# A change to a kernel

A Trainium2 kernel in raw Bass. Each change is traced through the code before it is run; then its result is given, and at the end why.

## The inputs

From the reference program:

~~~python
kernel_name = 'mk_seq_preln_d1_jaxref_r8_f338ad'
_drawn_inputs = setup_inputs
def setup_inputs(seed: int=0):
    np.random.seed(seed)
    _w = jnp.asarray
    def _L0_attn_setup():
        import jax, jax.numpy as jnp
        import numpy as np
        B, S, E, H, D = (4, 256, 128, 16, 64)
        def _large_negative_number(dtype):
            return jnp.asarray(-0.7 * jnp.finfo(dtype).max, dtype=dtype)
        key = jax.random.key(seed)
        k1, k2, k3 = jax.random.split(key, 3)
        x = jax.random.normal(k1, (B, S, E), dtype=jnp.float32)
        qkv_w = jax.random.normal(k2, (E, H, 3 * D), dtype=jnp.float32) * (1.0 / np.sqrt(E))
        qkv_b = jnp.zeros((H, 3 * D), dtype=jnp.float32)
        out_w = jax.random.normal(k3, (H, D, E), dtype=jnp.float32) * (1.0 / np.sqrt(H * D))
        out_b = jnp.zeros((E,), dtype=jnp.float32)
        return {'x': x, 'qkv_w': qkv_w, 'qkv_b': qkv_b, 'out_w': out_w, 'out_b': out_b}
    _L0_attn_in = _L0_attn_setup()
    def _L0_ffn_setup():
        import jax, jax.numpy as jnp
        import numpy as np
        TOP_K = 2
        def _ffn(x, gw, uw, dw):
            return jax.nn.silu(x @ gw.T) * (x @ uw.T) @ dw.T
        key = jax.random.key(seed)
        ks = jax.random.split(key, 8)
        w = lambda k, shape: jax.random.normal(k, shape, jnp.float32) * 0.02
        return dict(x=jax.random.normal(ks[0], (4, 256, 128), jnp.float32), gate_w=w(ks[1], (8, 128)), expert_gate=w(ks[2], (8, 352, 128)), expert_up=w(ks[3], (8, 352, 128)), expert_down=w(ks[4], (8, 128, 352)), shared_gate=w(ks[5], (352, 128)), shared_up=w(ks[6], (352, 128)), shared_down=w(ks[7], (128, 352)))
    _L0_ffn_in = _L0_ffn_setup()
    _d = {'L0_attn_x': _L0_attn_in['x'], 'L0_attn_qkv_w': _L0_attn_in['qkv_w'], 'L0_attn_qkv_b': _L0_attn_in['qkv_b'], 'L0_attn_out_w': _L0_attn_in['out_w'], 'L0_attn_out_b': _L0_attn_in['out_b'], 'L0_ffn_gate_w': _L0_ffn_in['gate_w'], 'L0_ffn_expert_gate': _L0_ffn_in['expert_gate'], 'L0_ffn_expert_up': _L0_ffn_in['expert_up'], 'L0_ffn_expert_down': _L0_ffn_in['expert_down'], 'L0_ffn_shared_gate': _L0_ffn_in['shared_gate'], 'L0_ffn_shared_up': _L0_ffn_in['shared_up'], 'L0_ffn_shared_down': _L0_ffn_in['shared_down']}
    _x0 = _d['L0_attn_x']
    _d['L0_attn_x'] = jax.random.normal(jax.random.fold_in(jax.random.key(seed), 1), (1, 2048, 128), dtype=_x0.dtype)
    del _x0
    return _d
def setup_inputs(seed=0):
    import zlib
    import numpy as np
    out = dict(_drawn_inputs(seed))
    spreads = {'L0_attn_qkv_b': (0.0, 0.1), 'L0_attn_out_b': (0.0, 0.1)}
    factors = {'L0_ffn_gate_w': 8.0,
     'L0_ffn_expert_gate': 8.0,
     'L0_ffn_expert_up': 8.0,
     'L0_ffn_expert_down': 8.0,
     'L0_ffn_shared_gate': 5.962,
     'L0_ffn_shared_up': 5.923,
     'L0_ffn_shared_down': 5.963}
    for name, (base, spread) in spreads.items():
        noise = np.random.default_rng([zlib.crc32(name.encode()), seed]).standard_normal(out[name].shape)
        drawn = base * np.exp(spread * noise) if base else spread * noise
        out[name] = jnp.asarray(drawn.astype(out[name].dtype))
    for name, factor in factors.items():
        out[name] = (out[name] * factor).astype(out[name].dtype)
    return out
~~~

## The kernel

This version passes the check below. Parts that the changes do not touch are left out, as marked.

~~~python
from contextlib import ExitStack
import concourse.bass as bass
from concourse import mybir
F32, F32R = mybir.dt.float32, mybir.dt.float32r
F16, BF16, U32 = mybir.dt.float16, mybir.dt.bfloat16, mybir.dt.uint32
ALU, ACT = mybir.AluOpType, mybir.ActivationFunctionType
AX_X = mybir.AxisListType.X
P = 128
T = 2048
BLK = 512
NB = T // BLK
NT = T // P
H, D = 16, 64
PAIRS = H // 2
# ... lines 15 to 17 left out
PRING, STRING, BGRING = 5, 2, 3
# ... lines 19 to 22 left out
F, FC = 352, 3
EXPERTS = 8
SHARED = EXPERTS
STEPS = NB * FC
HRING, SRING = 3, 2
FLAG = 2
TILES = T * 2 // P + EXPERTS - 1
EARLY = (T - EXPERTS * (P - 1) + P - 1) // P
EW = 2 * 2 * F + 2 * FC * P
XRING, YRING, AHEAD = 12, 12, 2
SKIP = 8192
ROW = P + 1
# ... lines 35 to 39 left out
CHUNKS = 8
V_SLOTS = ((8, 13), (5, 12))
ATT_SLOTS = ((6, 8), (10, 12), (16, 18))
ATT_LAST = (4, 6)
LAST_HEAD = {5: [("att_t", PAIRS - 1, 0)], 6: [("att_y", PAIRS - 1, 0)], 7: [("turn", 0)],
             9: [("att_t", PAIRS - 1, 1), ("rows_t", 0)], 10: [("att_y", PAIRS - 1, 1)], 11: [("turn", 1)],
             13: [("rows_t", 1)], 15: [("att_t", PAIRS - 1, 2)], 16: [("logits", 0)], 17: [("att_y", PAIRS - 1, 2)],
             18: [("ranks", 0)], 19: [("turn", 2)]}
STAGE_SLOTS = (9, 15)
MAX_FROM, MAX_TO, SHIFT_SLOT = 4, 18, 18
SPLIT_SLOT = 5
def ends_block(n):
    b, p = GROUPS[n]
    return p == 2 * b + 1
def max_width(t, c):
    return min(BLK, P * (t + 1) - BLK * c)
# ... lines 56 to 63 left out
    for task in tasks:
# ... lines 65 to 100 left out
        slots = trial
        slots[SHIFT_SLOT].insert(0, ("shift", h + 1))
    return slots
# ... lines 104 to 110 stand in the diff
TASKS = PROLOGUE + [t for slots in SLOTS for slot in slots for t in slot] + TAIL
NUMBER = {t: k for k, t in enumerate(TASKS)}
BG_TOTAL = len(TASKS)
assert len(NUMBER) == BG_TOTAL
def wait(eng, sem, value):
    if not isinstance(value, int) or value > 0:
        eng.wait_ge(sem, value)
def layer_kernel(nc, x_t, qkv_w, qk_bias_in, v_bias, out_w, out_bias, gate_w_t, ffn_w, out_rows):
    ctx = ExitStack()
    with ctx:
# ... lines 121 to 124 left out
        def sem(name):
            return ctx.enter_context(nc.semaphore(name))
# ... lines 127 to 129 left out
        res = sb("res", [P, T], F32)
        xn_hi = sb("xn_hi", [P, T], F32R)
        xn_lo = sb("xn_lo", [P, T], F32R)
        xn = sb("xn", [P, T], F32)
# ... lines 134 to 145 left out
        rstd = sb("rstd", [P, NT], F32)
        attn = sb("attn", [P, NT, ROW], F32)
# ... lines 148 to 159 left out
        ident = sb("ident", [P, P], F32)
# ... lines 161 to 172 left out
        top_w = sb("top_w", [P, NT, 2], F32)
# ... lines 174 to 181 left out
        stats = sb("stats", [P, NT, 6], F32)
        mean_var = sb("mean_var", [P, NT, 2], F32)
# ... lines 184 to 194 left out
        tile_row = sb("tile_row", [P, TILES], U32)
        tile_expert = sb("tile_expert", [P, TILES], U32)
        place_u = sb("place_u", [P, 2, NT], U32)
        masked = [junk[:, k, :] for k in range(BGRING)]
        sq = prob[:, 0:2, :].rearrange("p a b -> p (a b)")
        pflat = prob[:, :, :].rearrange("p a b -> p (a b)")
# ... lines 201 to 207 stand in the diff
        reach = wo_flat[:, 0:P].rearrange("p (e j) -> p e j", e=EXPERTS)
        hot_slot = wo_flat[:, P:2 * P].rearrange("p (r t e) -> p r t e", r=2, e=EXPERTS)
        terms = wo_flat[:, 2 * P:2 * P + 2 * DUMP * EXPERTS].rearrange("p (k i e) -> p k i e", k=2, e=EXPERTS)
# ... lines 211 to 232 left out
        gathered = [v_words[1][:, k * ROW:(k + 1) * ROW] for k in range(XRING)]
        t_x_hi = [xn_hi[:, k * P:(k + 1) * P] for k in range(2)]
        t_x_lo = [xn_hi[:, (2 + k) * P:(3 + k) * P] for k in range(2)]
        y_rows = big[:, 0:2 * T].bitcast(F32).rearrange("p (t r d) -> p t r d", r=2, d=P)
# ... lines 237 to 239 left out
        st = psum("st", [P, STRING, 2, BLK], F32)
        bg = psum("bg", [P, BGRING, BLK], F32)
        pv = psum("pv", [P, BLK], F32)
        pv4 = pv[:, 0:4 * (D + 1)].rearrange("p (j c) -> p j c", c=D + 1)
# ... lines 244 to 249 stand in the diff
        wo_landed, wo_hi_ready, wo_lo_ready = sem("wo_landed"), sem("wo_hi_ready"), sem("wo_lo_ready")
        w_hi_ready, w_lo_ready = sem("w_hi_ready"), sem("w_lo_ready")
# ... lines 252 to 262 left out
        bg_ready, bg_drained = sem("bg_ready"), sem("bg_drained")
        qk_hi_ready, k_hi_landed = sem("qk_hi_ready"), sem("k_hi_landed")
        q_hi_landed = [sem(f"q_hi_landed{b}") for b in range(NB)]
        k_lo_landed = [sem(f"k_lo_landed{b}") for b in range(NB)]
# ... lines 267 to 269 left out
        router, router_exp = sem("router"), sem("router_exp")
        shared_landed = sem("shared_landed")
# ... lines 272 to 278 stand in the diff
        x_scattered = [sem(f"x_scattered{g}") for g in range(2)]
        x_gathered = [sem(f"x_gathered{k}") for k in range(XRING)]
        y_stored = [sem(f"y_stored{k}") for k in range(YRING)]
        t_x_ready, t_x_hi_ready, t_x_lo_ready = sem("t_x_ready"), sem("t_x_hi_ready"), sem("t_x_lo_ready")
        t_gu_ready, t_silu_done, t_h_done, t_turned = sem("t_gu_ready"), sem("t_silu_done"), sem("t_h_done"), sem("t_turned")
# ... lines 284 to 289 stand in the diff
        out_stored = sem("out_stored")
        list_consts = sem("list_consts")
        N_CONST = 5
        def columns(n):
            b, p = GROUPS[n]
            return (256 if p == 2 * b + 1 else 0), BLK
        def blk(b):
            return slice(b * BLK, (b + 1) * BLK)
        def tile(t):
            return slice(t * P, (t + 1) * P)
        def drained(task):
            return NUMBER[task] + 1
# ... lines 302 to 311 left out
        def part_shape(ap, j):
            return ap if j < 2 else ap.rearrange("p (c d) -> p c d", c=FC)
# ... lines 314 to 323 stand in the diff
        @block.sync
        def _(sp):
            def pair_weights(i):
                s = i % 2
                sp.dma_start(w_raw[s][:], qkv_w[:, 2 * i:2 * i + 2, :]).then_inc(w_landed[s], 16)
                sp.dma_start(qk_bias[s][:], qk_bias_in[i, :, :]).then_inc(w_landed[s], 16)
            for b in range(NB):
                sp.dma_start(res[:, blk(b)], x_t[:, blk(b)]).then_inc(x_landed[b], 16)
            pair_weights(0)
            sp.dma_start(wo_all[:], out_w.rearrange("(i p) e -> p i e", p=P)).then_inc(wo_landed, 16)
            sp.dma_start(vb[:], v_bias).then_inc(wo_landed, 16)
            sp.dma_start(obias[:], out_bias).then_inc(small_landed, 16)
            sp.dma_start(gate_w[:], gate_w_t).then_inc(small_landed, 16)
            pair_weights(1)
            sp.dma_start(shared_w[:], ffn_w[SHARED, :, :]).then_inc(shared_landed, 16)
            def spread_head(h):
                s = h % 2
                def copy_q_hi(b):
                    sp.wait_ge(qk_hi_ready, h * NB + b + 1)
# ... lines 343 to 345 left out
                def copy_k_lo(b):
                    sp.wait_ge(q_hi_landed[b], (h + 1) * 32)
                    sp.wait_ge(bg_drained, drained(("qk", h, b)))
# ... lines 349 to 385 left out
            for h in range(H):
                i, s = divmod(h, 2)
                if s == 0 and 0 < i < PAIRS - 1:
                    sp.wait_ge(st_ready, h * NG + 1)
# ... lines 390 to 392 left out
            def expert_weights(e):
                sp.dma_start(experts[:, e, :].bitcast(F32), part_dram[e, :, :]).then_inc(e_landed[e], 16)
            sp.wait_ge(stage_stored, 32 * len(STAGED))
            sp.wait_ge(st_ready, (H - 1) * NG + 1)
            for e in range(3):
                expert_weights(e)
            sp.wait_ge(st_ready, H * NG)
            for e in range(3, EXPERTS):
                expert_weights(e)
            for i in range(TILES):
                if i == 0:
                    sp.wait_ge(table_ready, 1)
                    sp.wait_ge(x_scattered[0], 16 * NT)
                if i == EARLY:
                    sp.wait_ge(table_ready, 2)
                    sp.wait_ge(x_scattered[1], 16 * NT)
                if i >= XRING:
                    j = i - XRING
                    sp.wait_ge(y_stored[j % YRING], 16 * (j // YRING + 1))
                row = sp.value_load(tile_row[0:1, i:i + 1], min_val=0, max_val=CAP_ROWS - P)
                sp.dma_start(gathered[i % XRING], row_dram[bass.ds(row, P), :]).then_inc(x_gathered[i % XRING], 16)
            for k in range(YRING):
                sp.wait_ge(y_stored[k], 16 * len(range(k, TILES, YRING)))
            for c in range(CHUNKS):
# ... lines 417 to 422 stand in the diff
        @block.gpsimd
        def _(pool):
            nc.gpsimd.memset(ones_mean[:], 1.0 / P).then_inc(ones_ready, 1)
            nc.gpsimd.memset(ident[:], 0.0).then_inc(pool_self, 1)
            pool.wait_ge(pool_self, 1)
            nc.gpsimd.affine_select(out=ident[:], in_=ident[:], compare_op=ALU.not_equal, fill=1.0, base=0,
# ... lines 429 to 525 left out
        def _(act):
# ... lines 527 to 544 left out
            def second_copy(b):
                rows_done(act, b)
                t = slice(4 * b, 4 * b + 4)
                nc.scalar.copy(second[:, t, 0:P], attn[:, t, 0:P]).then_inc(second_ready, 1)
# ... lines 549 to 557 left out
            def split_pair_weights(i):
                act.wait_ge(w_landed[i % 2], (i // 2 + 1) * 32)
                nc.scalar.copy(w_hi[i % 2], w_raw[i % 2][:, :, 0:2 * D]).then_inc(w_hi_ready, 1)
            def split_out_weights(i):
                act.wait_ge(wo_landed, 32)
                nc.scalar.copy(wo_hi[i % 2], wo_all[:, i, :]).then_inc(wo_hi_ready, 1)
            def exps(h, n):
# ... lines 565 to 567 left out
                wait(act, p_used, G - PRING + 1)
# ... lines 569 to 574 left out
            nc.scalar.copy(ident_b[:], ident[:]).then_inc(consts, 1)
            act.wait_ge(masks_ready, 2)
            nc.scalar.copy(mask_cols_b[:], mask_cols[:]).then_inc(consts, 1)
# ... lines 578 to 582 left out
            for h in range(H):
                i, s = divmod(h, 2)
                for n in range(NG):
                    exps(h, n)
                    if n in STAGE_SLOTS and 0 <= 2 * (h - STAGE_FROM) < len(STAGED):
                        stage_high(2 * (h - STAGE_FROM) + STAGE_SLOTS.index(n))
                    if n == SPLIT_SLOT and s == 0 and i + 1 < PAIRS:
# ... lines 590 to 599 stand in the diff
            silu_of(0)
            second_copy(0)
            silu_of(1)
# ... lines 603 to 625 stand in the diff
                nc.scalar.copy(t_h_hi[i % 2], bg[:, i % 2, 0:FC * P]).then_inc(t_h_hi_ready, 1)
            def tile_y_low(i):
# ... lines 628 to 634 stand in the diff
                if i < TILES:
                    act.wait_ge(t_gu_ready, i + 1)
                    nc.scalar.activation(t_silu[i % 2], st[:, i % 2, 0, 0:F], ACT.Silu).then_inc(t_silu_done, 1)
                if 1 <= i <= TILES:
                    tile_h_hi(i - 1)
                if i + AHEAD < TILES:
                    tile_x_hi(i + AHEAD)
# ... lines 642 to 647 stand in the diff
                dve.wait_ge(ln_spread, b + 1)
                nc.vector.tensor_tensor(xn[:, blk(b)], xn[:, blk(b)], mean_bank[b], ALU.mult).then_inc(xn_ready, 1)
                if b:
# ... lines 651 to 655 left out
            def first_norm():
# ... lines 657 to 666 left out
                normal(NB - 1)
                low_part(NB - 1)
            steps = [0]
            def own(ins):
# ... lines 671 to 677 stand in the diff
                own(nc.vector.tensor_scalar(variance, mean_var[:, t, 1], EPS, None, ALU.add))
                own(nc.vector.tensor_scalar(halved.bitcast(U32), variance.bitcast(U32), 1, None, ALU.logical_shift_right))
                own(nc.vector.tensor_copy(copy, halved.bitcast(U32)))
                own(nc.vector.tensor_scalar(newton[:, 0, 0:n].bitcast(U32), copy, -1.0, float(RSQRT_SEED),
                                            ALU.mult, ALU.add))
                own(nc.vector.tensor_scalar(var_half[:, 0:n], variance, -0.5, None, ALU.mult))
                y, square = newton[:, 0, 0:n], halved
                for k, constant in enumerate(RSQRT_STEPS):
                    other = y
                    if scratch is not None:
                        other = copy
                        own(nc.vector.tensor_copy(copy, y))
                    own(nc.vector.tensor_tensor(square, other, y, ALU.mult))
                    own(nc.vector.tensor_tensor(square, square, var_half[:, 0:n], ALU.mult))
                    out = newton[:, 1, 0:n] if k == 0 else rstd[:, t]
                    last = nc.vector.scalar_tensor_tensor(out=out, in0=square, scalar=constant, in1=y, op0=ALU.add,
# ... lines 694 to 699 stand in the diff
                for t in range(4 * b, 4 * b + 4):
                    last = nc.vector.tensor_scalar(out[:, t, 0:P], source[:, tile(t % 4)], mean_var[:, t, 0:1],
                                                   rstd[:, t:t + 1], ALU.subtract, ALU.mult)
                return last
            def router_top(g, bank):
                t = tiles_of(g)
                logits = bank[:, 0:8 * EXPERTS].rearrange("p (t e) -> p t e", e=EXPERTS)
# ... lines 707 to 726 left out
                nc.vector.tensor_tensor(lg[:, t, 0:EXPERTS], logits, top[:, t, 0:1].broadcast_to([P, 8, EXPERTS]),
                                        ALU.subtract).then_inc(bg_drained, 1)
# ... lines 729 to 777 left out
            def early_tiles():
                tiles_counted(0, ALU.is_ge, 1)
                own(nc.vector.tensor_scalar(step, n_tiles, -float(P), float(T), ALU.mult, ALU.add))
                running_ends()
# ... lines 782 to 796 left out
            def background_task(task):
                k = NUMBER[task]
                bank = bg[:, k % BGRING]
# ... lines 800 to 811 left out
                elif task[0] == "v":
# ... lines 813 to 816 left out
                    nc.vector.tensor_tensor(v_quad(i % 2, q, D + 1, VW), quad, v_quad(i % 2, q, 0, D), ALU.subtract
                                            ).then_inc(bg_drained, 1)
                elif task[0] == "max":
                    h, t, c = task[1:]
                    width = max_width(t, c)
                    if c == t // 4:
                        nc.vector.tensor_tensor_reduce(
                            masked[k % BGRING][:, 0:width], bank[:, 0:width], mask_wide[:, BLK - width:BLK], 1.0,
                            -3.0e38, ALU.add, ALU.max, row_max[:, t, c:c + 1]).then_inc(bg_drained, 1)
                    else:
                        nc.vector.tensor_reduce(row_max[:, t, c:c + 1], bank, AX_X, ALU.max).then_inc(bg_drained, 1)
                    if (t, c) == (NT - 1, NB - 1):
                        dve.wait_ge(bg_drained, k + 1)
                        nc.vector.tensor_reduce(neg_max[:], row_max[:], AX_X, ALU.max, negate=True
                                                ).then_inc(neg_max_ready, 1)
                elif task[0] == "shift":
                    wait(dve, shift_landed, task[1] * 16)
                    nc.vector.tensor_copy(shift_row[:], bank[0:NT, 0:P]).then_inc(bg_drained, 1)
                elif task[0] == "att_t":
                    i, b = task[1:]
                    if i == PAIRS - 1:
                        nc.vector.tensor_copy(att_whole, bank).then_inc(bg_drained, 1)
                        return
                    nc.vector.tensor_copy(att_hi, bank).then_inc(att_hi_ready, 1)
                    dve.wait_ge(att_hi_ready, i * NB + b + 1)
                    nc.vector.tensor_tensor(att_lo, bank, att_hi, ALU.subtract).then_inc(bg_drained, 1)
# ... lines 843 to 873 stand in the diff
                elif task[0] == "logits":
                    router_top(task[1], bank)
                elif task[0] == "ranks":
                    places(task[1], bank)
            def normalise(h, n):
# ... lines 879 to 883 left out
                nc.vector.tensor_tensor(attn[:, 4 * b:4 * b + 4, s * D:(s + 1) * D], pv4[:, :, 0:D],
                                        rden[:, B % 2].broadcast_to([P, 4, D]), ALU.mult).then_inc(attn_ready, 1)
# ... lines 886 to 890 left out
            nc.vector.tensor_tensor(res_bias[:], pv[:, 256:257], obias[:], ALU.add).then_inc(res_bias_ready, 1)
# ... lines 892 to 896 left out
            for h in range(H):
                for n in range(NG):
# ... lines 899 to 903 left out
                    if h == 1 and n == 0:
                        dve.wait_ge(list_consts, 5)
                        nc.vector.tensor_copy(attn[:, :, P:P + 1].bitcast(U32), ids[:, 0]).then_inc(ids_ready, 1)
                    if h == H - 1 and n == 3:
                        nc.vector.tensor_copy(second[:, :, P:P + 1].bitcast(U32), ids[:, 1]).then_inc(ids_ready, 1)
            normalise(H - 1, NG - 1)
            def hidden(q):
                dve.wait_ge(silu_done, q + 1)
                wait(dve, down_done, q - HRING + 1)
                nc.vector.tensor_tensor(h32[q % HRING], silu[q % SRING], st[:, q % 2, 1, :], ALU.mult
                                        ).then_inc(h_ready, 1)
# ... lines 915 to 932 stand in the diff
            background_task(("ranks", 1))
            hidden(7)
# ... lines 935 to 948 stand in the diff
                nc.vector.tensor_tensor(t_h_lo[i % 2], bg[:, i % 2, 0:FC * P], t_h_hi[i % 2], ALU.subtract
                                        ).then_inc(t_h_lo_ready, 1)
            def tile_y(i):
                dve.wait_ge(t_y_low_ready, i + 1)
                wait(dve, y_stored[i % YRING], 16 * (i // YRING))
# ... lines 954 to 959 stand in the diff
                    nc.vector.tensor_tensor(t_h32[i % 2], t_silu[i % 2], st[:, i % 2, 1, 0:F], ALU.mult
                                            ).then_inc(t_h_done, 1)
                if 1 <= i <= TILES:
                    tile_h_lo(i - 1)
                if i + AHEAD < TILES:
                    tile_x_lo(i + AHEAD)
                if i >= 2:
                    tile_y(i - 2)
                if i == 2:
                    table(EARLY, TILES - EARLY)
# ... lines 970 to 986 stand in the diff
                nc.tensor.matmul(out, w_hi_ap, x_hi_ap, start=start, stop=False, skip_group_check=skip)
                nc.tensor.matmul(out, w_hi_ap, x_lo_ap, start=False, stop=False, skip_group_check=skip)
                return nc.tensor.matmul(out, w_lo_ap, x_hi_ap, start=False, stop=stop, skip_group_check=skip)
            def first_norm():
                for b in range(NB):
# ... lines 992 to 994 left out
                for b in range(NB):
                    pe.wait_ge(ln_sq, b + 1)
                    for t in range(4):
                        mm = nc.tensor.matmul(y_bank[b][:, t:t + 1], sq[:, tile(4 * b + t)], ones_mean[:, 0:1],
                                              start=True, stop=True)
                    mm.then_inc(ln_var, 1)
                for b in range(NB):
                    pe.wait_ge(ln_rstd, b + 1)
                    for t in range(4 * b, 4 * b + 4):
                        mm = nc.tensor.matmul(mean_bank[b][:, tile(t % 4)], rstd[:, t:t + 1].broadcast_to([P, P]),
                                              ident[:], start=True, stop=True)
                    mm.then_inc(ln_spread, 1)
            def background_task(task):
                k = NUMBER[task]
                bank = bg[:, k % BGRING]
                wait(pe, bg_drained, k - BGRING + 1)
                if task[0] == "qk":
# ... lines 1012 to 1015 left out
                    mm3(bank, w_hi[ws][:, s], w_lo[ws][:, s], xn_hi[:, blk(b)], xn_lo[:, blk(b)], True, True
                        ).then_inc(bg_ready, 1)
                elif task[0] == "v":
                    i, q = task[1:]
                    pe.wait_ge(w_landed[i % 2], (i // 2 + 1) * 32)
                    for r in range(4):
                        mm = nc.tensor.matmul(bank[:, tile(r)], xn[:, tile(4 * q + r)], w_raw[i % 2][:, :, 2 * D:3 * D],
                                              start=True, stop=True)
                    mm.then_inc(bg_ready, 1)
                elif task[0] == "max":
# ... lines 1026 to 1031 left out
                    mm = nc.tensor.matmul(bank[:, 0:width], q_hihi[s][:, tile(t)],
                                          k_lohi[s][:, c * BLK:c * BLK + width], start=True, stop=True)
                    mm.then_inc(bg_ready, 1)
                elif task[0] == "shift":
                    pe.wait_ge(neg_max_ready, task[1] + 1)
                    nc.tensor.transpose(bank[0:NT, 0:P], neg_max[:], ident[:]).then_inc(bg_ready, 1)
                elif task[0] == "att_t":
                    i, b = task[1:]
                    pe.wait_ge(attn_ready, (i * 2 + 1) * NB + b + 1)
                    for r in range(4):
                        mm = nc.tensor.transpose(bank[:, tile(r)], attn[:, 4 * b + r, 0:P], ident[:])
                    mm.then_inc(bg_ready, 1)
                elif task[0] == "att_y":
                    i, b = task[1:]
                    pe.wait_ge(bg_drained, drained(("att_t", i, b)))
                    if i == PAIRS - 1:
                        nc.tensor.matmul(bank, wo_all[:, i, :], att_whole, start=True, stop=True).then_inc(bg_ready, 1)
                        return
                    pe.wait_ge(wo_lo_ready, i + 1)
# ... lines 1051 to 1057 stand in the diff
                    for t in range(4):
                        mm = nc.tensor.transpose(bank[:, tile(t)], res[:, tile(4 * b + t)], ident[:])
                    mm.then_inc(bg_ready, 1)
                elif task[0] == "rows_t":
                    b = task[1]
                    rows_done(pe, b)
                    for t in range(4):
                        mm = nc.tensor.transpose(bank[:, tile(t)], attn[:, 4 * b + t, 0:P], ident[:])
                    mm.then_inc(bg_ready, 1)
                elif task[0] == "logits":
                    g = task[1]
                    pe.wait_ge(bg_drained, drained(("rows_t", 2 * g + 1)))
                    for t in range(8):
                        mm = nc.tensor.matmul(bank[:, t * EXPERTS:(t + 1) * EXPERTS], xn[:, tile(8 * g + t)], gate_w[:],
                                              start=True, stop=True)
                    mm.then_inc(bg_ready, 1)
                elif task[0] == "ranks":
# ... lines 1075 to 1078 left out
                    ranks = bank[:, 0:8 * EXPERTS].rearrange("p (t e) -> p t e", e=EXPERTS)
                    nc.tensor.matmul(ranks, tri[:], chosen[:, t], start=True, stop=False, skip_group_check=True)
                    if g:
                        nc.tensor.matmul(ranks, ones[:], chosen_sum[:, 0:1].broadcast_to([P, 8, EXPERTS]),
                                         start=False, stop=False, skip_group_check=True)
                    for k in range(7):
                        nc.tensor.matmul(ranks[:, k + 1:8], ones[:], chosen[:, 8 * g + k:8 * g + k + 1].broadcast_to(
# ... lines 1086 to 1097 stand in the diff
                lo, hi = columns(n)
                if k == 0:
                    wait(pe, exp_done, G - STRING + 1)
# ... lines 1101 to 1110 left out
                mm = nc.tensor.matmul(out, k_hi_one[s][0:D + 1, tile(kt)], q_lo_shift[s][0:D + 1, q],
                                      start=False, stop=not diagonal)
                if k == 1 and not diagonal:
                    mm.then_inc(st_ready, 1)
            def masks(n):
# ... lines 1116 to 1118 left out
                for k in range(2):
                    j = 2 * p + k - 4 * b
                    mm = nc.tensor.matmul(st[:, n % STRING, k, tile(j)], ident_b[:], mask_cols_b[:],
                                          start=False, stop=True)
                mm.then_inc(st_ready, 1)
            def p_times_v(h, n, k):
# ... lines 1125 to 1134 left out
                for j in range(max(0, kt - 4 * b), 4):
# ... lines 1136 to 1141 left out
                    mm = nc.tensor.matmul(out, p_lo[:, n % PRING, cols], v[:, 0:D + 1],
# ... lines 1143 to 1148 left out
            for i in range(PAIRS):
                mm = nc.tensor.matmul(pv[:, 256:257], wo_all[:, i, :], vb[:, i:i + 1],
# ... lines 1151 to 1178 left out
            def down(q):
                b, c = divmod(q, FC)
                pe.wait_ge(h_ready, q + 1)
                if c == 0:
                    wait(pe, shared_summed, b)
                    pe.wait_ge(attn_ready, H * NB)
                nc.tensor.matmul(pv[:, :], shared_w[:, (2 * FC + c) * P:(2 * FC + c + 1) * P], h32[q % HRING], start=(c == 0),
                                 stop=(c == FC - 1)).then_inc(down_done, 1)
            def gate_up_shared(q):
# ... lines 1188 to 1190 left out
                wait(pe, h_ready, q - 1)
                if c == 0:
                    pe.wait_ge(bg_drained, drained(("rows_t", b)))
# ... lines 1194 to 1200 left out
            background_task(("att_y", PAIRS - 1, 3))
            gate_up_shared(2)
            background_task(("turn", 3))
            down(0)
            gate_up_shared(3)
# ... lines 1206 to 1213 stand in the diff
            background_task(("logits", 1))
            down(5)
            gate_up_shared(6)
# ... lines 1217 to 1239 stand in the diff
                if i < 2:
                    pe.wait_ge(h_ready, STEPS)
                w_hi_e = gu_hi[:, bass.ds(e, 1), :].rearrange("p o c -> p (o c)")
                w_lo_e = gu_lo[:, bass.ds(e, 1), :].rearrange("p o c -> p (o c)")
                g, u = st[:, i % 2, 0, 0:F], st[:, i % 2, 1, 0:F]
# ... lines 1245 to 1249 left out
                nc.tensor.matmul(u, t_x_lo[i % 2], w_hi_e[:, F:2 * F], start=False, stop=True).then_inc(t_gu_ready, 1)
            def turn_hidden(i):
                pe.wait_ge(t_h_done, i + 1)
                wait(pe, t_h_lo_ready, i - 1)
                if i < 2:
                    pe.wait_ge(bg_drained, BG_TOTAL)
                for c in range(FC):
                    k = min(P, F - c * P)
                    mm = nc.tensor.transpose(bg[0:k, i % 2, tile(c)], t_h32[i % 2][:, c * P:c * P + k], ident[:])
                mm.then_inc(t_turned, 1)
            def tile_down(i, e):
                pe.wait_ge(t_h_lo_ready, i + 1)
                wait(pe, t_y_ready, i)
                both = down_parts[:, bass.ds(e, 1), :, :, :].rearrange("p o c k d -> p (o c k d)")
                for c in range(FC):
                    k = min(P, F - c * P)
                    nc.tensor.matmul(t_y_bank, t_h_hi[i % 2][0:k, tile(c)], both[0:k, 2 * c * P:2 * (c + 1) * P],
                                     start=(c == 0), stop=False, skip_group_check=True)
                for c in range(FC):
                    k = min(P, F - c * P)
                    mm = nc.tensor.matmul(t_y_bank[:, 0:P], t_h_lo[i % 2][0:k, tile(c)],
# ... lines 1271 to 1284 stand in the diff
                if 1 <= i <= TILES:
                    turn_hidden(i - 1)
                if i + AHEAD == EARLY:
                    pe.wait_ge(table_ready, 2)
                if i + AHEAD < TILES:
                    expert[i + AHEAD] = pe.value_load(tile_expert[0:1, i + AHEAD:i + AHEAD + 1], min_val=0,
                                                      max_val=EXPERTS - 1)
# ... lines 1292 to 1297 stand in the diff
    import numpy as np
    import concourse.bacc as bacc
    from concourse.bass_utils import run_bass_kernel_spmd
    def rows(*parts):
# ... lines 1302 to 1331 left out
~~~

## The check

Each version is built for the chip and then run in the instruction-level simulator with its race detector on. The run must end, and the outputs must be finite and agree with the reference within bounds. A version can fail by a data race, a semaphore race, a deadlock, NaN or inf, wrong values, a read of memory that it has not written, or a refusal by the build. The simulator fills memory that was never written with NaN and refuses most reads of bytes that still belong to an earlier tile.

## Change 1, to the kernel above

~~~diff
--- before.py
+++ after.py
@@ -104,7 +104,7 @@
 PROLOGUE = [("qk", 0, b) for b in range(NB)]
 PROLOGUE += [("v", 0, q) for q in range(4)] + max_tasks(0) + [("shift", 0)]
 TAIL = [("att_t", PAIRS - 1, 3), ("att_y", PAIRS - 1, 3), ("turn", 3), ("rows_t", 2), ("rows_t", 3), ("logits", 1),
-        ("ranks", 1), ("base", 0), ("base", 1), ("base", 2), ("base", 3)]
+        ("ranks", 1)]
 STAGED = [(e, j) for e in range(EXPERTS) for j in range(3)]
 STAGE_FROM = 1
 SLOTS = [background(h) for h in range(H)]
@@ -201,7 +201,7 @@
         v_words = [v[:].bitcast(F32) for v in v_flat]
         low_words = p_lo[:, :, :].rearrange("p a b -> p (a b)").bitcast(F32)
         high_words = p_hi[:, :, :].rearrange("p a b -> p (a b)").bitcast(F32)
-        att_whole, x_rows = xn[:, 3 * BLK:4 * BLK], xn[:, 2 * BLK:3 * BLK]
+        att_whole = xn[:, 3 * BLK:4 * BLK]
         second = v_words[0][:, 0:NT * ROW].rearrange("p (t c) -> p t c", c=ROW)
         wo_flat = wo_all[:, :, :].rearrange("p i e -> p (i e)")
         wr_flat = [w[:, :, :].rearrange("p s c -> p (s c)") for w in w_raw]
@@ -244,6 +244,10 @@
         mean_bank = [st[:, b // 2, b % 2, :] for b in range(NB)]
         y_bank = [bg[:, 0, :], bg[:, 1, :], bg[:, 2, :], pv[:, :]]
         t_y_bank = bg[:, 2, 0:2 * P]
+        t_x_bank = [bg[:, 0, 0:P], bg[:, 1, 0:P], pv[:, 0:P]]
+        def sum_bank(t):
+            return st[:, t % 2, t // 8, tile(t // 2 % 4)]
+        weight_diag = xn[:, :].rearrange("p (r t d) -> p r t d", r=2, d=P)
         x_landed = [sem(f"x_landed{b}") for b in range(NB)]
         small_landed = sem("small_landed")
         w_landed = [sem(f"w_landed{s}") for s in range(2)]
@@ -272,7 +276,7 @@
         stage_landed, stage_hi_ready, stage_lo_ready = sem("stage_landed"), sem("stage_hi_ready"), sem("stage_lo_ready")
         stage_stored, fill_ready, filled = sem("stage_stored"), sem("fill_ready"), sem("filled")
         e_landed = [sem(f"e_landed{e}") for e in range(EXPERTS)]
-        ln_stats, ln_rows, ids_ready = sem("ln_stats"), sem("ln_rows"), sem("ids_ready")
+        ln_stats, ids_ready = sem("ln_stats"), sem("ids_ready")
         second_ready, res_added = sem("second_ready"), sem("res_added")
         hot_ready, places_ready = sem("hot_ready"), sem("places_ready")
         table_ready, shared_summed = sem("table_ready"), sem("shared_summed")
@@ -284,6 +288,7 @@
         t_h_hi_ready, t_h_lo_ready, t_down_done, t_y_ready = sem("t_h_hi_ready"), sem("t_h_lo_ready"), sem("t_down_done"), sem("t_y_ready")
         t_y_low_ready = sem("t_y_low_ready")
         y_landed, y_added, out_ready = [sem(f"y_landed{c}") for c in range(CHUNKS)], sem("y_added"), sem("out_ready")
+        base_turned, diag_ready, y_summed, odd_ready = sem("base_turned"), sem("diag_ready"), sem("y_summed"), sem("odd_ready")
         gu_ready, silu_done, h_ready = sem("gu_ready"), sem("silu_done"), sem("h_ready")
         down_done = sem("down_done")
         lg_ready = sem("lg_ready")
@@ -314,10 +319,7 @@
         def tiles_of(g):
             return slice(8 * g, 8 * g + 8)
         def rows_done(eng, b):
-            if b == 2:
-                eng.wait_ge(ln_rows, 1)
-            else:
-                eng.wait_ge(bg_drained, drained(("turn", b)))
+            eng.wait_ge(bg_drained, drained(("turn", b)))
         def chunk(c):
             return slice(c * NT // CHUNKS, (c + 1) * NT // CHUNKS)
         block = ctx.enter_context(nc.Block())
@@ -417,6 +419,7 @@
                 sp.dma_start(y_rows[:, chunk(c)], y_back[:, chunk(c)]).then_inc(y_landed[c], 16)
             for c in range(CHUNKS):
                 sp.wait_ge(out_ready, c + 1)
+                sp.wait_ge(odd_ready, c + 1)
                 sp.dma_start(out_view[:, chunk(c), :], res[:, :].rearrange("p (t d) -> p t d", d=P)[:, chunk(c), :]
                              ).then_inc(out_stored, 16)
             sp.wait_ge(out_stored, 16 * CHUNKS)
@@ -590,10 +593,6 @@
                         split_pair_weights(i + 1)
                     if n == SPLIT_SLOT and s == 1 and i + 1 < PAIRS - 1:
                         split_out_weights(i + 1)
-            def base_copy(b):
-                act.wait_ge(bg_drained, NUMBER["base", b])
-                act.wait_ge(bg_ready, drained(("base", b)))
-                nc.scalar.copy(res[:, blk(b)], bg[:, NUMBER["base", b] % BGRING, :]).then_inc(bg_drained, 1)
             def silu_of(q):
                 act.wait_ge(gu_ready, q + 1)
                 nc.scalar.activation(silu[q % SRING], st[:, q % 2, 0, :], ACT.Silu).then_inc(silu_done, 1)
@@ -603,23 +602,18 @@
             second_copy(1)
             silu_of(2)
             silu_of(3)
+            second_copy(2)
             silu_of(4)
             turned_xn_copy(2)
+            silu_of(5)
             turned_xn_copy(3)
-            silu_of(5)
-            second_copy(2)
             second_copy(3)
-            for q in range(6, 10):
+            for q in range(6, STEPS):
                 silu_of(q)
-            base_copy(0)
-            silu_of(10)
-            base_copy(1)
-            silu_of(11)
-            base_copy(2)
             def tile_x_hi(i):
                 act.wait_ge(t_x_ready, i + 1)
                 wait(act, t_gu_ready, i - 1)
-                nc.scalar.copy(t_x_hi[i % 2], pv[:, 0:P]).then_inc(t_x_hi_ready, 1)
+                nc.scalar.copy(t_x_hi[i % 2], t_x_bank[min(i, 2)]).then_inc(t_x_hi_ready, 1)
             def tile_h_hi(i):
                 act.wait_ge(t_turned, i + 1)
                 wait(act, t_down_done, i - 1)
@@ -628,7 +622,6 @@
                 act.wait_ge(t_down_done, i + 1)
                 wait(act, t_y_ready, i - 1)
                 nc.scalar.copy(t_y_low[i % 2], t_y_bank[:, P:2 * P]).then_inc(t_y_low_ready, 1)
-            base_copy(3)
             tile_x_hi(0)
             tile_x_hi(1)
             for i in range(TILES + 2):
@@ -642,6 +635,12 @@
                 if i >= 2:
                     tile_y_low(i - 2)
             router_exps()
+            rows = res[:, :].rearrange("p (t d) -> p t d", d=P)
+            act.wait_ge(base_turned, 1)
+            for c in range(CHUNKS):
+                t = 2 * c + 1
+                act.wait_ge(y_summed, c + 1)
+                nc.scalar.copy(rows[:, t], sum_bank(t)).then_inc(odd_ready, 1)
         @block.vector
         def _(dve):
             def normal(b):
@@ -671,7 +670,15 @@
                 steps[0] += 1
                 ins.then_inc(router, 1)
                 dve.wait_ge(router, steps[0])
-            def inverse_deviation(t0, n, scratch):
+            def statistics(b, bank):
+                for t in range(4):
+                    last = nc.vector.bn_stats(stats[:, 4 * b + t, :], bank[:, tile(t)])
+                last.then_inc(ln_stats, 1)
+                dve.wait_ge(ln_stats, b + 1)
+                for t in range(4 * b, 4 * b + 4):
+                    last = nc.vector.bn_aggr(mean_var[:, t, :], stats[:, t, :])
+                own(last)
+            def inverse_deviation(t0, n, scratch, between=None):
                 t = slice(t0, t0 + n)
                 aside = [newton[:, 2 + k, 0:n] if scratch is None else scratch[:, 8 * k:8 * k + n] for k in range(3)]
                 variance, halved, copy = aside
@@ -694,6 +701,8 @@
                                                           op1=ALU.mult)
                     if k == 0:
                         own(last)
+                        if between:
+                            between()
                     y = out
                 return last
             def rows_of(out, source, b):
@@ -843,31 +852,17 @@
                 elif task[0] == "att_y":
                     i, b = task[1:]
                     added = nc.vector.tensor_tensor(res[:, blk(b)], res[:, blk(b)], bank, ALU.add)
-                    if i == PAIRS - 1 and b < 2:
+                    if i == PAIRS - 1 and b < 3:
                         added.then_inc(res_added, 1)
                     else:
                         added.then_inc(bg_drained, 1)
                 elif task[0] == "turn":
                     b = task[1]
-                    for t in range(4):
-                        last = nc.vector.bn_stats(stats[:, 4 * b + t, :], bank[:, tile(t)])
-                    last.then_inc(ln_stats, 1)
-                    dve.wait_ge(ln_stats, b + 1)
-                    for t in range(4 * b, 4 * b + 4):
-                        last = nc.vector.bn_aggr(mean_var[:, t, :], stats[:, t, :])
-                    own(last)
-                    if b < 2:
-                        att = ("att_y", PAIRS - 1, b)
-                        inverse_deviation(4 * b, 4, bg[:, NUMBER[att] % BGRING]).then_inc(bg_drained, 1)
-                        dve.wait_ge(bg_drained, drained(att))
-                        rows_of(attn, bank, b).then_inc(bg_drained, 1)
-                    elif b == 2:
-                        nc.vector.tensor_copy(x_rows, bank).then_inc(bg_drained, 1)
-                    else:
-                        dve.wait_ge(bg_drained, drained(("turn", 2)))
-                        own(inverse_deviation(8, 8, None))
-                        rows_of(attn, x_rows, 2).then_inc(ln_rows, 1)
-                        rows_of(attn, bank, 3).then_inc(bg_drained, 1)
+                    statistics(b, bank)
+                    att = ("att_y", PAIRS - 1, b)
+                    inverse_deviation(4 * b, 4, bg[:, NUMBER[att] % BGRING]).then_inc(bg_drained, 1)
+                    dve.wait_ge(bg_drained, drained(att))
+                    rows_of(attn, bank, b).then_inc(bg_drained, 1)
                 elif task[0] == "rows_t":
                     b = task[1]
                     nc.vector.tensor_copy(xn[:, blk(b)], bank).then_inc(bg_drained, 1)
@@ -915,18 +910,23 @@
             def base_sum(b):
                 dve.wait_ge(down_done, FC * (b + 1))
                 nc.vector.tensor_tensor(res[:, blk(b)], res[:, blk(b)], pv[:, :], ALU.add).then_inc(shared_summed, 1)
+            def last_norm():
+                bank = bg[:, NUMBER["turn", 3] % BGRING]
+                dve.wait_ge(bg_ready, drained(("turn", 3)))
+                statistics(3, bank)
+                hidden(2)
+                own(inverse_deviation(12, 4, None, lambda: hidden(3)))
+                rows_of(attn, bank, 3).then_inc(bg_drained, 1)
             background_task(("att_t", PAIRS - 1, 3))
             hidden(0)
             background_task(("att_y", PAIRS - 1, 3))
             hidden(1)
-            background_task(("turn", 3))
-            hidden(2)
-            hidden(3)
-            early_tiles()
+            last_norm()
             hidden(4)
             base_sum(0)
+            early_tiles()
+            hidden(5)
             table(0, EARLY)
-            hidden(5)
             background_task(("logits", 1))
             hidden(6)
             base_sum(1)
@@ -935,14 +935,13 @@
             early_taken()
             hidden(8)
             hidden(9)
+            base_sum(2)
+            hidden(10)
             late_tiles()
-            hidden(10)
-            base_sum(2)
             hidden(11)
-            base_sum(3)
             def tile_x_lo(i):
                 dve.wait_ge(t_x_hi_ready, i + 1)
-                nc.vector.tensor_tensor(t_x_lo[i % 2], pv[:, 0:P], t_x_hi[i % 2], ALU.subtract
+                nc.vector.tensor_tensor(t_x_lo[i % 2], t_x_bank[min(i, 2)], t_x_hi[i % 2], ALU.subtract
                                         ).then_inc(t_x_lo_ready, 1)
             def tile_h_lo(i):
                 dve.wait_ge(t_h_hi_ready, i + 1)
@@ -954,6 +953,7 @@
                 nc.vector.tensor_tensor(t_y[i % YRING], t_y_bank[:, 0:P], t_y_low[i % 2], ALU.add).then_inc(t_y_ready, 1)
             tile_x_lo(0)
             tile_x_lo(1)
+            base_sum(3)
             for i in range(TILES + 2):
                 if i < TILES:
                     dve.wait_ge(t_silu_done, i + 1)
@@ -970,17 +970,20 @@
                 if i == 3:
                     top_differences()
             router_weights()
+            for r in range(2):
+                nc.vector.tensor_tensor(
+                    weight_diag[:, r], ident[:].rearrange("p (o d) -> p o d", o=1).broadcast_to([P, NT // 2, P]),
+                    top_w[:, 1:NT:2, r:r + 1].broadcast_to([P, NT // 2, P]), ALU.mult).then_inc(diag_ready, 1)
             rows = res[:, :].rearrange("p (t d) -> p t d", d=P)
+            dve.wait_ge(base_turned, 1)
             for c in range(CHUNKS):
                 dve.wait_ge(y_landed[c], 16)
-                for r in range(2):
-                    for t in range(NT)[chunk(c)]:
-                        last = nc.vector.scalar_tensor_tensor(out=rows[:, t], in0=y_rows[:, t, r, :], scalar=top_w[:, t, r:r + 1],
-                                                              in1=rows[:, t], op0=ALU.mult, op1=ALU.add)
-                    if r == 0:
-                        last.then_inc(y_added, 1)
-                        dve.wait_ge(y_added, c + 1)
-                last.then_inc(out_ready, 1)
+                t = 2 * c
+                nc.vector.scalar_tensor_tensor(out=rows[:, t], in0=y_rows[:, t, 0, :], scalar=top_w[:, t, 0:1],
+                                               in1=sum_bank(t), op0=ALU.mult, op1=ALU.add).then_inc(y_added, 1)
+                dve.wait_ge(y_added, c + 1)
+                nc.vector.scalar_tensor_tensor(out=rows[:, t], in0=y_rows[:, t, 1, :], scalar=top_w[:, t, 1:2],
+                                               in1=rows[:, t], op0=ALU.mult, op1=ALU.add).then_inc(out_ready, 1)
         @block.tensor
         def _(pe):
             def mm3(out, w_hi_ap, w_lo_ap, x_hi_ap, x_lo_ap, start, stop, skip=False):
@@ -1051,7 +1054,7 @@
                     mm3(bank, wo_hi[i % 2], wo_lo[i % 2], att_hi, att_lo, True, True).then_inc(bg_ready, 1)
                 elif task[0] == "turn":
                     b = task[1]
-                    if b < 2:
+                    if b < 3:
                         pe.wait_ge(res_added, b + 1)
                     else:
                         pe.wait_ge(bg_drained, drained(("att_y", PAIRS - 1, b)))
@@ -1086,12 +1089,6 @@
                             [P, 7 - k, EXPERTS]), start=False, stop=(k == 6), skip_group_check=True)
                     nc.tensor.matmul(bank[:, 8 * EXPERTS:9 * EXPERTS], ones[:], chosen_sum[:, g], start=True, stop=True,
                                      skip_group_check=True).then_inc(bg_ready, 1)
-                elif task[0] == "base":
-                    b = task[1]
-                    pe.wait_ge(shared_summed, b + 1)
-                    for t in range(4):
-                        mm = nc.tensor.transpose(bank[:, tile(t)], res[:, tile(4 * b + t)], ident[:])
-                    mm.then_inc(bg_ready, 1)
             def scores(h, n, k):
                 G, s = h * NG + n, h % 2
                 b, p = GROUPS[n]
@@ -1206,8 +1203,8 @@
             down(1)
             gate_up_shared(4)
             down(2)
+            background_task(("rows_t", 2))
             gate_up_shared(5)
-            background_task(("rows_t", 2))
             background_task(("rows_t", 3))
             down(3)
             down(4)
@@ -1217,23 +1214,20 @@
             gate_up_shared(7)
             background_task(("ranks", 1))
             down(6)
-            background_task(("base", 0))
             gate_up_shared(8)
             down(7)
-            background_task(("base", 1))
             gate_up_shared(9)
             down(8)
             gate_up_shared(10)
             down(9)
-            background_task(("base", 2))
             gate_up_shared(11)
             down(10)
-            down(11)
-            background_task(("base", 3))
             def tile_x(i):
                 pe.wait_ge(x_gathered[i % XRING], 16 * (i // XRING + 1))
-                wait(pe, t_x_lo_ready, i)
-                nc.tensor.transpose(pv[:, 0:P], gathered[i % XRING][:, 0:P], ident[:]).then_inc(t_x_ready, 1)
+                if i >= AHEAD:
+                    pe.wait_ge(shared_summed, NB)
+                    pe.wait_ge(t_x_lo_ready, i)
+                nc.tensor.transpose(t_x_bank[min(i, 2)], gathered[i % XRING][:, 0:P], ident[:]).then_inc(t_x_ready, 1)
             def gate_up(i, e):
                 pe.wait_ge(t_x_lo_ready, i + 1)
                 wait(pe, t_h_done, i - 1)
@@ -1271,14 +1265,15 @@
                                           both[0:k, 2 * c * P:(2 * c + 1) * P],
                                           start=False, stop=(c == FC - 1), skip_group_check=True)
                 mm.then_inc(t_down_done, 1)
-            for e in range(EXPERTS):
-                pe.wait_ge(e_landed[e], 16)
-            pe.wait_ge(shared_summed, NB)
             pe.wait_ge(table_ready, 1)
+            pe.wait_ge(bg_drained, BG_TOTAL)
             expert = {}
             for i in range(AHEAD):
                 expert[i] = pe.value_load(tile_expert[0:1, i:i + 1], min_val=0, max_val=EXPERTS - 1)
                 tile_x(i)
+            down(11)
+            for e in range(EXPERTS):
+                pe.wait_ge(e_landed[e], 16)
             for i in range(TILES + 2):
                 if i < TILES:
                     gate_up(i, expert[i])
@@ -1292,6 +1287,19 @@
                     tile_x(i + AHEAD)
                 if i >= 2:
                     tile_down(i - 2, expert.pop(i - 2))
+            pe.wait_ge(t_h_done, TILES)
+            for t in range(NT):
+                mm = nc.tensor.matmul(sum_bank(t), res[:, tile(t)], ident[:], start=True, stop=(t % 2 == 0),
+                                      skip_group_check=True)
+            mm.then_inc(base_turned, 1)
+            pe.wait_ge(diag_ready, 2)
+            for c in range(CHUNKS):
+                t = 2 * c + 1
+                pe.wait_ge(y_landed[c], 16)
+                nc.tensor.matmul(sum_bank(t), weight_diag[:, 0, c], y_rows[:, t, 0, :], start=False, stop=False,
+                                 skip_group_check=True)
+                nc.tensor.matmul(sum_bank(t), weight_diag[:, 1, c], y_rows[:, t, 1, :], start=False, stop=True,
+                                 skip_group_check=True).then_inc(y_summed, 1)
 def kernel(L0_attn_x, L0_attn_qkv_w, L0_attn_qkv_b, L0_attn_out_w, L0_attn_out_b, L0_ffn_gate_w,
            L0_ffn_expert_gate, L0_ffn_expert_up, L0_ffn_expert_down, L0_ffn_shared_gate, L0_ffn_shared_up,
            L0_ffn_shared_down):
~~~

### Trace

1. Hunk by hunk.
- TAIL: four `base` tasks dropped, so the task list now ends with `ranks 1`.
- Names: `x_rows` dropped. `t_x_bank` (bg 0, bg 1, pv), `sum_bank` (the four `st` banks) and `weight_diag` (over `xn`) added.
- Semaphores: `ln_rows` removed. `base_turned`, `diag_ready`, `y_summed`, `odd_ready` added. `rows_done` now always waits on `bg_drained`.
- sync: the output store waits on `odd_ready` too.
- ACT: `base_copy` removed, copies reordered, odd rows copied from `sum_bank`.
- DVE: `statistics`, a `between` hook, and `att_y` for b<3 now increments `res_added`. `turn` takes one path, turn 3 becomes `last_norm`, `base_sum` calls move, `weight_diag` is built, and even rows are summed from PSUM.
- PE: `turn` waits on `res_added` for b<3, `rows_t` 2 is earlier, `base` is gone, and `down(11)` follows the first two `tile_x`. A final block writes the sums into `st`.

2. Dropped names. Every printed use of `ln_rows`, `x_rows` and `base` is removed with its definition. `BG_TOTAL` is `len(TASKS)`, so `pe.wait_ge(bg_drained, BG_TOTAL)` is four lower.

3. Counting `bg_drained` around block 2. Is one increment per task still in task order? LAST_HEAD puts `("att_y", PAIRS - 1, 2)` in slot 17, `("ranks", 0)` in slot 18 and `("turn", 2)` in slot 19. Call the `att_y` number k; ranks 0 is then k+1 and turn 2 is k+2. Before `att_y` the count is k. `if i == PAIRS - 1 and b < 3: added.then_inc(res_added, 1)` leaves it at k. Ranks 0 then drains on DVE and brings it to k+1. Its incrementing line inside `places` is left out, but the total needs one per task.

4. Turn 2 on DVE with those numbers. `inverse_deviation(8, 4, ...).then_inc(bg_drained, 1)` will make k+2. Next stands `dve.wait_ge(bg_drained, drained(att))`, which asks for k+1. Ranks 0 has already met it. So `rows_of(attn, bank, 2)` can start while the last `scalar_tensor_tensor` is still writing `rstd[:, 8:12]`, and its first instruction reads `rstd[:, 8:9]`. The Trainium skill's VectorE page says that the drain does not make a same-engine read after write safe and that AWS's compiler treats one as needing a semaphore. For b=0 (slots 6, 7) and b=1 (slots 10, 11) the two tasks are adjacent, so the same wait asks for exactly the increment of the last instruction. Only b=2 loses its order: an unordered read after write on `rstd`.

5. Does PE overrun the scratch bank too? `att_t` 3 is k+3, uses bank k%3 and waits for k+1, already met during turn 2. It also has `pe.wait_ge(attn_ready, (i * 2 + 1) * NB + b + 1)`, which is 64. That last increment comes from `normalise(H - 1, NG - 1)`, issued on DVE after turn 2, so this overlap is held off. PE's turn 2 itself waits for `res_added` 3 and count k; both arrive, so no stall is visible there.

6. `last_norm`. Turn 3 follows `att_y` 3, which uses `bg_drained` as before. `statistics(3, bank)` waits for `ln_stats` 4, after three earlier increments. `hidden(2)` needs `silu_done` 3, and `hidden(3)` needs `down_done` 1, from `down(0)`, issued after PE's turn 3. ACT's `silu_of(3)` precedes `second_copy(2)`, which waits for turn 2 only. The `own` around `inverse_deviation` orders `rstd[:, 12:16]`. No cycle.

7. Shared expert order. PE issues `rows_t` 2 before `gate_up_shared(5)`, and step 6 of the shared work needs `rows_t` 2 drained; that holds. `down(9)` waits for `shared_summed` 3, given by `base_sum(2)` after `down_done` 9; DVE issues it after `hidden(9)`, so `down(9)` is not needed first. `down(11)` needs `hidden(11)`, issued before `tile_x_lo(0)`, and `base_sum(3)` comes after `tile_x_lo(1)`, whose `tile_x(1)` precedes `down(11)` on PE. It closes without a circle.

8. `t_x_bank`. Tiles 0 and 1 go to bg 0 and bg 1 after `BG_TOTAL`. Tile 2 goes to `pv` only after `pe.wait_ge(shared_summed, NB)`. `turn_hidden(0)` reuses bg 0 after `t_h_done` 1, which follows `gate_up(0)` and hence `t_x_lo_ready` 1. Those banks are ordered.

9. Shapes of the final block. `xn` holds 2048 = 2·8·128 words, so `weight_diag[:, 0, c]` is [128, 128]. The `top_w` slice is [P, 8, 1] broadcast. Each DVE sum has one tensor input in PSUM. These are legal.

10. Written bits in `sum_bank`. Tiles 1, 3, 5, 7 lie in bank `st[:, 1, 0]`, columns 0, 128, 256, 384. Each first matmul has `start=True`. By the PSUM page a first matmul clears the bits of the whole 2 KiB bank, so tile 7's start leaves tiles 1, 3, 5 with clear bits and their data intact. At c=0 the `weight_diag` matmul with `start=False` onto tile 1 therefore overwrites the residual base instead of adding. Tile 7 adds properly; 9, 11, 13 fail like 1. Six tiles of sixteen would come out finite and wrong. `skip_group_check=True` only silences the group check.

11. Who shares the odd bank at the end? At c=0 PE increments `y_summed` to 1 after tile 1, and ACT runs `nc.scalar.copy(rows[:, t], sum_bank(t))` on `st[:, 1, 0]`. PE's c=1 waits only for `y_landed[1]`, then writes tile 3 in that same bank and the same quadrants. Nothing makes PE wait for `odd_ready`. The PSUM page calls any such pair a collision even at different columns. Middle trip c=5 repeats it in `st[:, 1, 1]`; c=7 has no later write. The even banks are safe, since DVE waits for `base_turned` and PE writes only odd ones afterwards.

12. Sync store of chunk c waits for both `out_ready` and `odd_ready`, which cover tiles 2c and 2c+1. That part is complete.

13. Weighing. Step 4 is met first in time: the wait value k+1 is satisfied by ranks 0, leaving `rstd` unordered. Step 11 adds an independent bank conflict. Step 10's wrong sums would show only if the run reached the comparison. The forecast is a data race, first expected at turn 2.

Verdict before the run: it fails with a data race (chance of passing: 4 in 100).

### Result

The version failed with a data race.

~~~text
RaceCondition: Single-core race (core 0)
READ(rstd) without proper synchronization with prior op WRITE(rstd) which is DVE instruction #1455, but this READ is only synchronized with DVE instructions through #1454.
Prior Instruction I-6623 : DVE TensorScalarPtr wait:S[router]>=45 out=[dt.float32@rstd_set+8:[[16, 128], [1, 4]]] in=[dt.float32@bg_set+1032:[[1536, 128], [1, 4]], 1.5000006, dt.float32@newton_set+8:[[40, 128], [1, 4]]] op0=AluOpType.add reverse0=False op1=AluOpType.mult reverse1=False apply_transpose=False is_tensor_scalar_addr=False is_scalar_tensor_tensor=True is_tensor_tensor_scan=False negate_second_output=False  update:S[bg_drained]++1
Current Instruction I-6625 : DVE TensorScalarPtr wait:S[bg_drained]>=819 out=[dt.float32@attn_set+1032:[[2064, 128], [1, 128]]] in=[dt.float32@bg_set+512:[[1536, 128], [1, 128]], dt.float32@mean_var_set+16:[[32, 128], [1, 1]], dt.float32@rstd_set+8:[[16, 128], [1, 1]]] op0=AluOpType.subtract reverse0=False op1=AluOpType.mult reverse1=False apply_transpose=False is_tensor_scalar_addr=False is_scalar_tensor_tensor=False is_tensor_tensor_scan=False negate_second_output=False 
~~~

## Trying a fix

Step 4 found this: I-6625 waits for `bg_drained` 819, `drained(att)`, which ranks 0 already supplied, not I-6623's increment. The wait must count `NUMBER["turn", b]`, equal for b=0 and 1. Steps 10 and 11 need their own repair: whole odd sums, one bank user at once.

~~~diff
--- before.py
+++ after.py
@@ -862,5 +862,5 @@
                     att = ("att_y", PAIRS - 1, b)
                     inverse_deviation(4 * b, 4, bg[:, NUMBER[att] % BGRING]).then_inc(bg_drained, 1)
-                    dve.wait_ge(bg_drained, drained(att))
+                    dve.wait_ge(bg_drained, NUMBER["turn", b])
                     rows_of(attn, bank, b).then_inc(bg_drained, 1)
                 elif task[0] == "rows_t":
@@ -1289,6 +1289,6 @@
                     tile_down(i - 2, expert.pop(i - 2))
             pe.wait_ge(t_h_done, TILES)
-            for t in range(NT):
-                mm = nc.tensor.matmul(sum_bank(t), res[:, tile(t)], ident[:], start=True, stop=(t % 2 == 0),
+            for t in range(0, NT, 2):
+                mm = nc.tensor.matmul(sum_bank(t), res[:, tile(t)], ident[:], start=True, stop=True,
                                       skip_group_check=True)
             mm.then_inc(base_turned, 1)
@@ -1297,4 +1297,7 @@
                 t = 2 * c + 1
                 pe.wait_ge(y_landed[c], 16)
+                wait(pe, odd_ready, c)
+                nc.tensor.matmul(sum_bank(t), res[:, tile(t)], ident[:], start=True, stop=False,
+                                 skip_group_check=True)
                 nc.tensor.matmul(sum_bank(t), weight_diag[:, 0, c], y_rows[:, t, 0, :], start=False, stop=False,
                                  skip_group_check=True)
~~~

For block 2 the wait becomes k+2, reached only by the last write of `rstd[:, 8:12]`. Each odd tile now opens, adds both terms and is copied before the next `start=True`; ACT overwrites its part of `res` only after `y_summed`. The new `odd_ready` wait closes no circle. The remaining risk is memory that left-out lines may share with `xn`, or their waits around the moved tasks; a pass is more likely than not. Chance of passing: 80 in 100.

The patched version passed the check.

The run confirms that the three hunks together pass, and the patched version was not run on a chip. The new wait value cures the reported race. The hunks for steps 10 and 11 answer the trace, but no run tested them alone. They give up overlap: the odd base matmuls now follow `y_landed`, and each waits for the previous ACT copy, even at c=4, where the bank changes.

## Why change 1 failed

A count stands for one task's end only while no other increment can reach it first; the code's arithmetic gives that rule. Before the change block 2 had its own order: `own(inverse_deviation(8, 8, None))`.

A chip would be exposed too: the VectorE page measures a per-partition scalar read stale when the next op follows with no effective semaphore. This pair was not run on one.

The trace in hindsight. The forecast was right, and steps 3 and 4 decided it. Step 3 rested on the left-out drain in `places`; the results fit it. The overlap that step 5 weighs did not show in the patched run, which keeps that `attn_ready` wait. Step 9 is loose in one place: only the first of a chunk's two DVE sums reads PSUM, and the second reads SBUF alone; both are legal. The faults in steps 10 and 11 were not reached in the failing run. The patched version has neither: each odd tile's base and both its terms form one unbroken group, and `wait(pe, odd_ready, c)` keeps PE out of the bank until ACT has copied the previous tile. Its pass agrees with both findings without a message proving them.

To carry over. When an increment of a counting semaphore is moved to a later instruction, recount every wait that relied on it. Another increment that can now come first can meet the old value, so the wait must count that one as well or get its order in another way.
